# A change to a kernel

A Trainium2 kernel in Tile. Each change is traced through the code before it is run; then its result is given, and at the end why.

## The inputs

From the reference program:

~~~python
kernel_name = 'mk_prb_d1_jaxref_r4_2cd30c'
def setup_inputs(seed: int=0):
    np.random.seed(seed)
    _w = jnp.asarray
    def _L0_attn_setup():
        import jax, jax.numpy as jnp
        import numpy as np
        NUM_HEADS = 16
        HIDDEN = 256
        HEAD_DIM = HIDDEN // NUM_HEADS
        B, L = (1, 512)
        key = jax.random.key(seed)
        ks = jax.random.split(key, 5)
        scale = 1.0 / np.sqrt(HIDDEN)
        x = jax.random.normal(ks[0], (B, L, HIDDEN), dtype=jnp.float32)
        Wq = jax.random.normal(ks[1], (HIDDEN, HIDDEN), dtype=jnp.float32) * scale
        Wk = jax.random.normal(ks[2], (HIDDEN, HIDDEN), dtype=jnp.float32) * scale
        Wv = jax.random.normal(ks[3], (HIDDEN, HIDDEN), dtype=jnp.float32) * scale
        Wo = jax.random.normal(ks[4], (HIDDEN, HIDDEN), dtype=jnp.float32) * scale
        return {'x': x, 'Wq': Wq, 'Wk': Wk, 'Wv': Wv, 'Wo': Wo}
    _L0_attn_in = _L0_attn_setup()
    def _L0_ffn_setup():
        import jax, jax.numpy as jnp
        import numpy as np
        B, S, H, I, E, TOP_K = (1, 512, 256, 512, 8, 2)
        key = jax.random.key(seed)
        ks = jax.random.split(key, 6)
        x = jax.random.normal(ks[0], (B, S, H), dtype=jnp.float32)
        Wr = jax.random.normal(ks[1], (H, E), dtype=jnp.float32) * (1.0 / np.sqrt(H))
        br = jnp.zeros((E,), dtype=jnp.float32)
        W1 = jax.random.normal(ks[2], (E, H, I), dtype=jnp.float32) * (1.0 / np.sqrt(H))
        W3 = jax.random.normal(ks[3], (E, H, I), dtype=jnp.float32) * (1.0 / np.sqrt(H))
        W2 = jax.random.normal(ks[4], (E, I, H), dtype=jnp.float32) * (1.0 / np.sqrt(I))
        return {'x': x, 'Wr': Wr, 'br': br, 'W1': W1, 'W3': W3, 'W2': W2}
    _L0_ffn_in = _L0_ffn_setup()
    _d = {'L0_attn_x': _L0_attn_in['x'], 'L0_attn_Wq': _L0_attn_in['Wq'], 'L0_attn_Wk': _L0_attn_in['Wk'], 'L0_attn_Wv': _L0_attn_in['Wv'], 'L0_attn_Wo': _L0_attn_in['Wo'], 'L0_ffn_Wr': _L0_ffn_in['Wr'], 'L0_ffn_br': _L0_ffn_in['br'], 'L0_ffn_W1': _L0_ffn_in['W1'], 'L0_ffn_W3': _L0_ffn_in['W3'], 'L0_ffn_W2': _L0_ffn_in['W2']}
    _x0 = _d['L0_attn_x']
    _d['L0_attn_x'] = jax.random.normal(jax.random.fold_in(jax.random.key(seed), 1), (8, 1024, 256), dtype=_x0.dtype)
    del _x0
    return _d
~~~

## The kernel

This version passes the check below. Parts that the changes do not touch are left out, as marked.

~~~python
from contextlib import ExitStack
import concourse.bass as bass
import concourse.tile as tile
from concourse import mybir
from concourse._compat import with_exitstack
from concourse.masks import make_identity
F32 = mybir.dt.float32
I32 = mybir.dt.int32
AF = mybir.ActivationFunctionType
ALU = mybir.AluOpType
AX = mybir.AxisListType
P = 128
HEADS = 16
HD = 16
HALF = P // HD
PAIR = 2 * HD
EPS_NORM = 1e-5
EPS_DEN = 1e-6
@with_exitstack
def tile_attention_moe(
# ... lines 21 to 29 left out
    w1: bass.AP,
    w3: bass.AP,
    w2: bass.AP,
    out: bass.AP,
):
    nc = tc.nc
    B, L, H = x.shape
    E, _, I = w1.shape
    KC = H // P
    IC = I // P
    TB = 512
    NCH = TB // P
    N = B * L
    NBLK = N // TB
    BLK_PER_SEQ = L // TB
    NT = N // P
# ... lines 46 to 56 stand in the diff
    dram = ctx.enter_context(tc.tile_pool(name="dram", bufs=1, space=bass.MemoryType.DRAM))
    one = ctx.enter_context(tc.tile_pool(name="one", bufs=1))
    two = ctx.enter_context(tc.tile_pool(name="two", bufs=2))
    four = ctx.enter_context(tc.tile_pool(name="four", bufs=4))
    masked = ctx.enter_context(tc.tile_pool(name="masked", bufs=8))
# ... lines 62 to 82 stand in the diff
    wr_sb = const.tile([P, KC, E], F32, name="wr_sb")
    br_sb = const.tile([P, E], F32, name="br_sb")
    nc.scalar.dma_start(out=wr_sb, in_=wr.rearrange("(k p) e -> p k e", p=P))
    nc.scalar.dma_start(out=br_sb, in_=br.partition_broadcast(P))
    nc.scalar.dma_start(out=wq_sb, in_=wqT.rearrange("(k p) o -> p k o", p=P))
    nc.scalar.dma_start(out=wkv_sb[:, :, 0, :], in_=wkT.rearrange("(k p) o -> p k o", p=P))
    nc.scalar.dma_start(out=wkv_sb[:, :, 1, :], in_=wvT.rearrange("(k p) o -> p k o", p=P))
    nc.scalar.dma_start(out=wo_sb, in_=woT.rearrange("(k p) o -> p k o", p=P))
    ident = const.tile([P, P], F32, name="ident")
    make_identity(nc, ident)
    causal = const.tile([P, P], F32, name="causal")
    nc.gpsimd.memset(causal, 1.0)
    nc.gpsimd.affine_select(
        out=causal, in_=causal, pattern=[[1, P]], compare_op=ALU.is_ge,
        fill=0.0, base=0, channel_multiplier=-1,
    )
    before = const.tile([P, P], F32, name="before")
# ... lines 100 to 104 left out
    ones = const.tile([P, P], F32, name="ones")
    nc.gpsimd.memset(ones, 1.0)
    own = const.tile([P, HALF], F32, name="own")
    nc.gpsimd.memset(own, 1.0)
    nc.gpsimd.affine_select(
        out=own, in_=own, pattern=[[-HD, HALF]], compare_op=ALU.is_ge,
        fill=0.0, base=0, channel_multiplier=1,
    )
    nc.gpsimd.affine_select(
        out=own, in_=own, pattern=[[HD, HALF]], compare_op=ALU.is_ge,
        fill=0.0, base=HD - 1, channel_multiplier=-1,
    )
    def iota(name, n, step, base, mult):
        it = const.tile([P, n], F32, name=name)
        nc.gpsimd.iota(
            it, pattern=[[step, n]], base=base, channel_multiplier=mult,
# ... lines 121 to 127 stand in the diff
    for j in range(2):
        nc.gpsimd.iota(
            entry[:, bass.ts(j, NT), 0], pattern=[[P, NT]], base=1, channel_multiplier=1,
            allow_small_or_imprecise_dtypes=True,
        )
    count = f_one.tile([P, E, 1], F32, name="count")
    nc.gpsimd.iota(
        count[:, :, 0], pattern=[[N, E]], base=0, channel_multiplier=0,
        allow_small_or_imprecise_dtypes=True,
    )
    neg_half = const.tile([P, NCH], F32, name="neg_half")
    nc.gpsimd.memset(neg_half, -0.5)
    par = const.tile([P, 2], F32, name="par")
    nc.vector.tensor_reduce(
        par, own.rearrange("p (r a) -> p a r", a=2), op=ALU.add, axis=AX.X
    )
    heads = const.tile([P, P], F32, name="heads")
# ... lines 145 to 192 stand in the diff
                nc.tensor.transpose(
# ... lines 194 to 203 stand in the diff
                nc.tensor.matmul(
                    lg_ps[:, c, :], lhsT=xnT[:, k, bass.ts(c, P)], rhs=wr_sb[:, k, :],
                    start=(k == 0), stop=(k == KC - 1),
                )
        nc.vector.tensor_tensor(
# ... lines 209 to 225 stand in the diff
        for j in range(2):
            best.append(f_two.tile([P, n], F32, tag=f"best{j}", name="best"))
            nc.vector.tensor_reduce(best[j], lg, op=ALU.max, axis=AX.X)
            same = work("same", n, E)
            nc.vector.tensor_tensor(
                same, lg, best[j].unsqueeze(2).to_broadcast([P, n, E]), ALU.is_equal
            )
            nc.vector.tensor_tensor(same, same, desc_b, ALU.mult)
            first = work("first", n)
            nc.vector.tensor_reduce(first, same, op=ALU.max, axis=AX.X)
            hits.append(f_two.tile([P, n, E], F32, tag=f"hit{j}", name="hit"))
            nc.vector.tensor_tensor(
                hits[j], desc_b, first.unsqueeze(2).to_broadcast([P, n, E]), ALU.is_equal
            )
            if j == 0:
                rest = work("rest", n, E)
# ... lines 242 to 255 left out
        tot = f_two.tile([P, E, n], F32, tag="tot", name="tot")
        nc.vector.tensor_copy(tot, cnt_ps[:, 1])
        pos = f_two.tile([P, E, n], F32, tag="pos", name="pos")
        reset = new[:, :, 0:n]
        if n < MOST:
            reset = f_one.tile([P, E, n], F32, tag="reset", name="reset")
            nc.vector.tensor_copy(reset, new[:, :, 0:n])
        nc.vector.tensor_tensor_scan(
            pos.rearrange("p e t -> p (e t)"), reset.rearrange("p e t -> p (e t)"),
            tot.rearrange("p e t -> p (e t)"), 0.0, ALU.mult, ALU.add,
        )
        nc.vector.tensor_tensor(tot, pos, tot, ALU.subtract)
        nc.vector.tensor_tensor(tot, tot, count.to_broadcast([P, E, n]), ALU.add)
        nc.vector.tensor_tensor(count, count, pos[:, :, n - 1 : n], ALU.add)
        nc.vector.tensor_tensor(pos, cnt_ps[:, 0], tot, ALU.add)
# ... lines 271 to 277 stand in the diff
        nc.vector.tensor_tensor(diff, best[1], best[0], ALU.subtract)
        nc.scalar.activation(diff, diff, AF.Exp)
        den2 = work("den2", n)
        nc.vector.tensor_scalar(den2, diff, 1.0, None, ALU.add)
        wt = work("wt", n)
        nc.vector.reciprocal(wt, den2)
        nc.vector.tensor_copy(entry[:, tiles, 1], wt)
# ... lines 285 to 291 stand in the diff
            i = j * NT + T
            nc.gpsimd.indirect_dma_start(
                out=maps_d[(2 * T + j) % MAPS][:, :],
                out_offset=bass.IndirectOffsetOnAxis(ap=slot_i[:, i : i + 1], axis=0),
                in_=entry[:, i, :], in_offset=None,
            )
        del unmapped[:n]
    def other_tokens():
        rank_ps = ps_y.tile([P, 2, E], F32, tag="y", name="rank_ps")
        nc.tensor.matmul(
            rank_ps.rearrange("p t e -> p (t e)"), lhsT=before,
            rhs=others.rearrange("p t e -> p (t e)"), start=True, stop=False,
            skip_group_check=True,
        )
        nc.tensor.matmul(
            rank_ps[:, 1, :], lhsT=ones, rhs=others[:, 0, :], start=False, stop=True,
            skip_group_check=True,
        )
        rank = f_one.tile([P, 2, E], F32, name="rank")
        nc.vector.tensor_copy(rank, rank_ps)
        other = f_one.tile([P, E], F32, name="other")
# ... lines 313 to 319 stand in the diff
                )
                nc.tensor.matmul(
                    num_ps[:, e : e + 1], lhsT=at, rhs=entry[:, T, 0:1],
                    start=(T == 0), stop=(T == 1),
# ... lines 324 to 416 stand in the diff
        nc.scalar.activation(neg[:, :n], neg[:, :n], AF.Exp, scale=-1.0)
        nc.vector.scalar_tensor_tensor(dst, z, 0.0, neg[:, :n], ALU.max, ALU.add)
    def own_v(va, c, a, b):
        pairs = va[:, c, a:b].rearrange("p g s d -> p g (s d)")
# ... lines 421 to 436 stand in the diff
            for k in range(KC):
                nc.tensor.matmul(
                    z, lhsT=wq_sb[:, k, bass.ts(o, P)], rhs=xnT[:, k, :],
                    start=(k == 0), stop=(k == KC - 1),
                )
            elu1(qT[:, o, :], z, TB)
            for a in range(2):
                nc.scalar.mul(qm[:, o, a, :], qT[:, o, :], par[:, a : a + 1])
            yield
        for c in range(NCH):
            z = ps_mm.tile([P, 2, H], F32, tag="mm", name="zkv")
            for k in range(KC):
                nc.tensor.matmul(
                    z.rearrange("p a h -> p (a h)"),
                    lhsT=xnT[:, k, bass.ts(c, P)],
# ... lines 452 to 460 left out
        fresh = t % BLK_PER_SEQ == 0
        qks = []
        for o in range(KC):
            tp = ps_t.tile([P, TB], F32, tag="t", name="tp")
# ... lines 465 to 485 left out
    def scores(t, c):
        qT, qm, kT, kn, va, rden = blocks[t]
        first = t % BLK_PER_SEQ == 0 and c == 0
        last = t % BLK_PER_SEQ == BLK_PER_SEQ - 1 and c == NCH - 1
        span = bass.ts(c, P)
        s_ps = [ps_mm.tile([P, KC, 2, P], F32, tag="mm", name="s_ps") for r in range(4)]
        for hh in range(KC):
            for r in range(4):
                rows = slice(32 * r, 32 * r + 32)
# ... lines 495 to 519 left out
    def weigh(t, c, s_sb, before_c):
        qT, qm, kT, kn, va, rden = blocks[t]
        first = t % BLK_PER_SEQ == 0 and c == 0
        span = bass.ts(c, P)
        o_ps = ps_t.tile([P, KC, P], F32, tag="t", name="o_ps")
        if not first:
            for hh in range(KC):
                nc.tensor.matmul(
                    o_ps[:, hh, :], lhsT=before_c[:, hh, :], rhs=qT[:, hh, span],
                    start=(hh == 0), stop=False, skip_group_check=True,
                )
        for hh in range(KC):
            for a in range(2):
                for r in range(4):
                    nc.tensor.matmul(
                        o_ps[32 * r : 32 * r + 32, hh, :],
                        lhsT=va[:, c, 4 * hh + r, a, :],
                        rhs=s_sb[r][:, 2 * hh + a, :],
                        start=(first and a == 0), stop=(a == 1), skip_group_check=True,
                    )
        oT = two.tile([P, KC, P], F32, tag="oT", name="oT")
        nc.vector.scalar_tensor_tensor(
            oT, rden[:, :, span], 1.0 / EPS_DEN, o_ps, ALU.min, ALU.mult
# ... lines 543 to 594 stand in the diff
        waiting = scores(t, 0)
        yield
        for c in range(NCH):
# ... lines 598 to 640 stand in the diff
        for k in range(KC):
# ... lines 642 to 658 stand in the diff
        for s in range(2):
            ps = ps_mm.tile([P, IC, P], F32, tag="mm", name="gu_ps")
            for i in range(IC):
                for k in range(KC):
                    nc.tensor.matmul(
                        ps[:, i, :], lhsT=w13[:, s, k, bass.ts(i, P)], rhs=xgT[j][:, k, :],
# ... lines 665 to 694 stand in the diff
            ffn_weights(j + 2)
        if j < NF:
            ffn_hidden(j)
        if j + 1 < NF:
# ... lines 699 to 739 stand in the diff
    import concourse.bacc as _bacc
    import concourse.tile as _tile
    from concourse import mybir as _mybir
    from concourse.bass_utils import run_bass_kernel_spmd as _run
    given = {
        "x": inputs["L0_attn_x"],
        "wqT": _np.asarray(inputs["L0_attn_Wq"]).T,
        "wkT": _np.asarray(inputs["L0_attn_Wk"]).T,
        "wvT": _np.asarray(inputs["L0_attn_Wv"]).T,
        "woT": _np.asarray(inputs["L0_attn_Wo"]).T,
# ... lines 750 to 753 left out
        "w2": inputs["L0_ffn_W2"],
# ... lines 755 to 757 left out
    for name, a in given.items():
        a = _np.ascontiguousarray(a)
        arrays[f"in_{name}_dram"] = a
        args.append(nc.dram_tensor(f"in_{name}_dram", a.shape, _mybir.dt.from_np(a.dtype), kind="ExternalInput").ap())
    shape, dtype = _OUT
    args.append(nc.dram_tensor("out_0_dram", shape, _mybir.dt.from_np(_np.dtype(dtype)), kind="ExternalOutput").ap())
# ... lines 764 to 767 left out
~~~

## The check

Each version is built for the chip and then run in the instruction-level simulator with its race detector on. The run must end, and the outputs must be finite and agree with the reference within bounds. A version can fail by a data race, a semaphore race, a deadlock, NaN or inf, wrong values, a read of memory that it has not written, or a refusal by the build. The simulator fills memory that was never written with NaN and refuses most reads of bytes that still belong to an earlier tile. Tile gives a tile its slot at its first write; tiles of one tag take their slots in the order in which the code first writes them, while other ready work may be reordered; a deadlock over slots is found when the kernel is built. The race detector takes semaphore waits and drains, with what follows from them, as order. Queue order serves between TensorE's matmuls and transposes, except in the row-tile case below; on another engine it does not order a compute instruction's write after an earlier compute instruction's read, whatever the distance. It also counts as data races, when nothing orders them, two engines on one PSUM bank and 32-partition quadrant, reads included; two matmuls from different row tiles of one tiling mode into one bank and quadrant; and two Pool instructions in which different Q7 cores both read or both write the same 16 partitions, the cores being counted from each operand's start partition. A wait on an engine's compute instruction covers its earlier compute instructions. Most reads of SBUF or PSUM bytes last written under another tensor's name are refused, padding included.

## Change 1, to the kernel above

~~~diff
--- before.py
+++ after.py
@@ -46,11 +46,15 @@
     NS = 2 * NT
     assert NS == P
     NF = NS + E - 1
-    NFP = NF + 1
+    FB = 4
+    FT = FB * NCH
+    N1 = (2 * FT * P - E * (P - 1) + P - 1) // P
+    N2 = NF - N1
+    assert N2 <= P
     MAPS = 4
     ROWS = N // P
-    MROWS = (E - 1) * ROWS + NFP
-    ROUNDS = {1: 0, 4: 2, 7: 5, 10: 8, 13: 11, 15: 14}
+    MROWS = E * ROWS + P
+    ROUND = 2
     xf = x.flatten_outer_dims().rearrange("(t c p) h -> t p c h", p=P, c=NCH)
     of = out.flatten_outer_dims().rearrange("(t c p) h -> t p c h", p=P, c=NCH)
     const = ctx.enter_context(tc.tile_pool(name="const", bufs=1))
@@ -62,21 +66,32 @@
     ps_mm = ctx.enter_context(tc.tile_pool(name="ps_mm", bufs=4, space=bass.MemoryType.PSUM))
     ps_y = ctx.enter_context(tc.tile_pool(name="ps_y", bufs=2, space=bass.MemoryType.PSUM))
     ps_t = ctx.enter_context(tc.tile_pool(name="ps_t", bufs=2, space=bass.MemoryType.PSUM))
-    front = ctx.enter_context(ExitStack())
-    f_one = front.enter_context(tc.tile_pool(name="f_one", bufs=1))
-    f_two = front.enter_context(tc.tile_pool(name="f_two", bufs=2))
-    f_three = front.enter_context(tc.tile_pool(name="f_three", bufs=3))
-    f_four = front.enter_context(tc.tile_pool(name="f_four", bufs=4))
+    f_one = ctx.enter_context(tc.tile_pool(name="f_one", bufs=1))
+    f_two = ctx.enter_context(tc.tile_pool(name="f_two", bufs=2))
+    f_x = ctx.enter_context(tc.tile_pool(name="f_x", bufs=3))
+    early = ctx.enter_context(ExitStack())
+    e_one = early.enter_context(tc.tile_pool(name="e_one", bufs=1))
+    e_two = early.enter_context(tc.tile_pool(name="e_two", bufs=2))
+    xn1_d = dram.tile([FT * P, H], F32, name="xn1_d")
     xn_d = dram.tile([N, H], F32, name="xn_d")
     xnT_d = dram.tile([NBLK, P, KC * TB], F32, name="xnT_d")
     maps_d = [dram.tile([MROWS * P, 2], F32, name=f"map{i}_d") for i in range(MAPS)]
+    xn1_f = xn1_d.rearrange("(t c p) h -> t p c h", p=P, c=NCH)
     xn_f = xn_d.rearrange("(t c p) h -> t p c h", p=P, c=NCH)
     out_rows = out.flatten_outer_dims()
+    xbs = {}
+    for t in range(FB):
+        xbs[t] = e_one.tile([P, NCH, H], F32, name=f"xb{t}")
+        nc.sync.dma_start(out=xbs[t], in_=xf[t])
     def load_x(t):
-        xb = f_four.tile([P, NCH, H], F32, tag="xb", name=f"xb{t}")
-        nc.sync.dma_start(out=xb, in_=xf[t])
-        return xb
-    xbs = {t: load_x(t) for t in range(3)}
+        xbs[t] = f_x.tile([P, NCH, H], F32, tag="xb", name=f"xb{t}")
+        nc.scalar.dma_start(out=xbs[t], in_=xf[t])
+    w2_sb = const.tile([P, E * IC * H], F32, name="w2_sb")
+    w2_v = w2_sb.rearrange("p (e c h) -> p e c h", e=E, c=IC)
+    for e in range(E):
+        last_w2 = nc.sync.dma_start(
+            out=w2_v[:, e], in_=w2[e].rearrange("(c p) h -> p c h", p=P)
+        )
     wq_sb = const.tile([P, KC, H], F32, name="wq_sb")
     wkv_sb = const.tile([P, KC, 2, H], F32, name="wkv_sb")
     wo_sb = const.tile([P, KC, H], F32, name="wo_sb")
@@ -121,7 +136,7 @@
             allow_small_or_imprecise_dtypes=True,
         )
         return it
-    cols = iota("cols", NFP, 1, 0, 0)
+    cols = iota("cols", P, 1, 0, 0)
     desc = iota("desc", E, -1, E, 0)
     row = iota("row", 1, 0, 0, 1)
     entry = const.tile([P, NS, 2], F32, name="entry")
@@ -145,48 +160,65 @@
     nc.vector.tensor_copy(
         heads.rearrange("p (h d) -> p h d", d=HD), own.unsqueeze(2).to_broadcast([P, HALF, HD])
     )
-    vas = []
-    for pool in (const, f_one):
-        vas.append(pool.tile([P, NCH, HALF, 2, PAIR], F32, name="va"))
-        nc.gpsimd.memset(vas[-1], 0.0)
-    blank = f_one.tile([P, MROWS * 2], F32, name="blank")
-    nc.vector.memset(blank, 0.0)
-    for i in range(MAPS):
-        nc.sync.dma_start(out=maps_d[i].rearrange("(p s) w -> p (s w)", p=P), in_=blank)
+    va = const.tile([P, NCH, HALF, 2, PAIR], F32, name="va")
+    nc.gpsimd.memset(va, 0.0)
+    blank = f_one.tile([P, MROWS // 2], F32, name="blank")
+    nc.gpsimd.memset(blank, 0.0)
     causal_b = causal.unsqueeze(1).to_broadcast([P, 4, P])
     heads_b = heads.unsqueeze(1).to_broadcast([P, KC, P])
     lg_all = f_one.tile([P, NT, E], F32, name="lg_all")
-    def moments(t):
-        xb = xbs[t]
-        st = f_three.tile([P, NCH, 6], F32, tag="st", name="st")
-        mv = f_three.tile([P, NCH, 2], F32, tag="mv", name="mv")
-        for c in range(NCH):
-            nc.vector.bn_stats(st[:, c, :], xb[:, c, :])
-            nc.vector.bn_aggr(mv[:, c, :], st[:, c, :])
-        ve = f_three.tile([P, NCH], F32, tag="ve", name="ve")
-        nc.vector.tensor_scalar(ve, mv[:, :, 1], EPS_NORM, None, ALU.add)
-        less = f_three.tile([P, NCH], F32, tag="less", name="less")
-        nc.vector.tensor_scalar(less, mv[:, :, 0], -1.0, None, ALU.mult)
-        rstd = f_three.tile([P, NCH], F32, tag="rstd", name="rstd")
-        nc.gpsimd.tensor_tensor(rstd, ve, neg_half, ALU.pow)
-        norms[t] = mv, less, rstd
     norms = {}
     turned = {}
+    def moments(t, n):
+        def small(name, *shape, dtype=F32):
+            return f_two.tile([P, n * NCH, *shape], dtype, tag=name, name=name)
+        st = small("st", 6)
+        mv = small("mv", 2)
+        for c in range(n * NCH):
+            nc.vector.bn_stats(st[:, c, :], xbs[t + c // NCH][:, c % NCH, :])
+            nc.vector.bn_aggr(mv[:, c, :], st[:, c, :])
+        v = small("v")
+        nc.vector.tensor_scalar(v, mv[:, :, 1], EPS_NORM, None, ALU.add)
+        if t < FB:
+            y = small("y0")
+            nc.gpsimd.tensor_tensor(y, v, neg_half, ALU.pow)
+        else:
+            half = small("half")
+            nc.vector.tensor_scalar(half, v, -0.5, None, ALU.mult)
+            bits = small("bits", dtype=I32)
+            nc.vector.tensor_scalar(bits, v.bitcast(I32), 1, None, ALU.arith_shift_right)
+            nc.vector.tensor_scalar(bits, bits, -1.0, float(0x5F3759DF), ALU.mult, ALU.add)
+            y = bits.bitcast(F32)
+            for i in range(4):
+                sq = small("sq")
+                nc.vector.tensor_tensor(sq, y, y, ALU.mult)
+                nc.vector.tensor_tensor(sq, sq, half, ALU.mult)
+                y_new = small(f"y{i % 2}")
+                nc.vector.scalar_tensor_tensor(y_new, sq, 1.5, y, ALU.add, ALU.mult)
+                y = y_new
+        less = small("less")
+        nc.vector.scalar_tensor_tensor(less, mv[:, :, 0], -1.0, y, ALU.mult, ALU.mult)
+        for i in range(n):
+            norms[t + i] = less[:, bass.ts(i, NCH)], y[:, bass.ts(i, NCH)]
     def normalise(t):
         xb = xbs.pop(t)
-        mv, less, rstd = norms.pop(t)
-        xn = f_three.tile([P, NCH, H], F32, tag="xn", name="xn")
+        less, rstd = norms.pop(t)
+        xn = f_two.tile([P, NCH, H], F32, tag="xn", name="xn")
         for c in range(NCH):
-            if c % 2:
-                nc.scalar.add(xn[:, c, :], xb[:, c, :], less[:, c : c + 1])
-                nc.scalar.mul(xn[:, c, :], xn[:, c, :], rstd[:, c : c + 1])
+            if t < FB and c % 2 == 0:
+                nc.vector.tensor_scalar(
+                    xn[:, c, :], xb[:, c, :], rstd[:, c : c + 1], less[:, c : c + 1],
+                    ALU.mult, ALU.add,
+                )
             else:
-                nc.vector.tensor_scalar(
-                    xn[:, c, :], xb[:, c, :], mv[:, c, 0:1], rstd[:, c : c + 1],
-                    ALU.subtract, ALU.mult,
-                )
-        nc.sync.dma_start(out=xn_f[t], in_=xn)
-        xnT = f_three.tile([P, KC, TB], F32, tag="xnT", name="xnT")
+                nc.scalar.activation(
+                    xn[:, c, :], xb[:, c, :], AF.Identity, bias=less[:, c : c + 1],
+                    scale=rstd[:, c : c + 1],
+                )
+        if t < FB:
+            nc.scalar.dma_start(out=xn1_f[t], in_=xn)
+        nc.scalar.dma_start(out=xn_f[t], in_=xn)
+        xnT = (two if t == 0 else f_two).tile([P, KC, TB], F32, tag="xnT", name="xnT")
         for k in range(KC):
             tp = ps_t.tile([P, TB], F32, tag="t", name="tp")
             for c in range(NCH):
@@ -194,10 +226,11 @@
                     tp[:, bass.ts(c, P)], xn[:, c, bass.ts(k, P)], ident
                 )
             nc.scalar.copy(xnT[:, k, :], tp)
-        nc.scalar.dma_start(out=xnT_d[t], in_=xnT.rearrange("p k l -> p (k l)"))
+        if t > 0:
+            nc.scalar.dma_start(out=xnT_d[t], in_=xnT.rearrange("p k l -> p (k l)"))
         turned[t] = xnT
     def logits(t):
-        xnT = turned.pop(t)
+        xnT = turned[t]
         lg_ps = ps_y.tile([P, NCH, E], F32, tag="y", name="lg_ps")
         for c in range(NCH):
             for k in range(KC):
@@ -209,17 +242,18 @@
             lg_all[:, bass.ts(t, NCH), :], lg_ps,
             br_sb.unsqueeze(1).to_broadcast([P, NCH, E]), ALU.add,
         )
-    MOST = 3 * NCH
+    MOST = FT
     new = f_one.tile([P, E, MOST], F32, name="new")
     nc.gpsimd.memset(new, 1.0)
     nc.gpsimd.memset(new[:, :, 0:1], 0.0)
     slot_i = f_one.tile([P, NS], I32, name="slot_i")
+    slot_f = e_one.tile([P, 2, FT], F32, name="slot_f")
     others = f_one.tile([P, 2, E], F32, name="others")
     def route(a, b):
         n = (b - a) * NCH
         tiles = slice(a * NCH, b * NCH)
         def work(name, *shape):
-            return f_three.tile([P, *shape], F32, tag=f"w{len(shape)}", name=name)
+            return f_two.tile([P, *shape], F32, tag=f"w{len(shape)}", name=name)
         desc_b = desc.unsqueeze(1).to_broadcast([P, n, E])
         lg = lg_all[:, tiles, :]
         hits, best = [], []
@@ -271,7 +305,7 @@
         for j in range(2):
             mine = work("mine", n, E)
             nc.vector.tensor_tensor(mine, pos.rearrange("p e t -> p t e"), hits[j], ALU.mult)
-            slot = work("slot", n)
+            slot = slot_f[:, j, :] if a == 0 else work("slot", n)
             nc.vector.tensor_reduce(slot, mine, op=ALU.add, axis=AX.X)
             nc.vector.tensor_copy(slot_i[:, j * NT + a * NCH : j * NT + b * NCH], slot)
         diff = work("diff", n)
@@ -285,7 +319,9 @@
         nc.vector.tensor_tensor(
             entry[:, NT + a * NCH : NT + b * NCH, 1], diff, wt, ALU.mult
         )
-        unmapped.extend((T, j) for T in range(a * NCH, b * NCH) for j in range(2))
+        for T in range(a * NCH, b * NCH):
+            turned.pop(T // NCH, None)
+            unmapped.extend((T, j) for j in range(2))
     unmapped = []
     def to_maps(n):
         for T, j in unmapped[:n]:
@@ -313,7 +349,7 @@
         num_ps = ps_y.tile([P, E], F32, tag="y", name="num_ps")
         for e in range(E):
             for T in range(2):
-                at = f_three.tile([P, P], F32, tag="at", name="at")
+                at = f_two.tile([P, P], F32, tag="at", name="at")
                 nc.vector.tensor_scalar(
                     at, cols[:, 0:P], rank[:, T, e : e + 1], others[:, T, e : e + 1],
                     ALU.is_equal, ALU.mult,
@@ -324,93 +360,152 @@
                 )
         nc.vector.tensor_copy(other, num_ps)
         return other
-    def sizes():
-        rows_i = f_one.tile([P, E], I32, name="rows_i")
-        size = f_one.tile([P, E], F32, name="size")
+    def sizes(up):
+        rows_i = f_two.tile([P, E], I32, tag="rows_i", name="rows_i")
+        size = f_two.tile([P, E], F32, tag="size", name="size")
         nc.vector.tensor_scalar(size, desc, float(N), float(-E * N), ALU.mult, ALU.add)
         nc.vector.tensor_tensor(size, count[:, :, 0], size, ALU.add)
-        nc.vector.tensor_scalar(rows_i, size, float(P - 1), None, ALU.add)
+        nc.vector.tensor_scalar(rows_i, size, float(P - 1 if up else 0), None, ALU.add)
         nc.vector.tensor_scalar(rows_i, rows_i, 7, None, ALU.arith_shift_right)
-        rows = f_one.tile([P, E], F32, name="rows")
+        rows = f_two.tile([P, E], F32, tag="rows", name="rows")
         nc.vector.tensor_copy(rows, rows_i)
-        upto = f_one.tile([P, E], F32, name="upto")
+        return rows
+    def add_up(rows, name):
+        upto = f_one.tile([P, E], F32, name=name)
         nc.vector.tensor_tensor_scan(
             upto, ones[:, 0:1].to_broadcast([P, E]), rows, 0.0, ALU.mult, ALU.add
         )
-        room = f_one.tile([P, E], F32, name="room")
-        nc.vector.tensor_scalar(room, rows, -1.0, float(ROWS), ALU.mult, ALU.add)
-        where_i = []
-        for i in range(2):
-            j_at = f_one.tile([P, 1], F32, name="j_at")
-            nc.vector.tensor_scalar(j_at, row, float(i * P), None, ALU.add)
-            done = f_one.tile([P, E - 1], F32, name="done")
-            nc.vector.tensor_scalar(
-                done, upto[:, 0 : E - 1], j_at[:, 0:1], None, ALU.is_le
-            )
-            nc.vector.tensor_tensor(done, done, room[:, 0 : E - 1], ALU.mult)
-            where = f_one.tile([P, 1], F32, name="where")
-            nc.vector.tensor_reduce(where, done, op=ALU.add, axis=AX.X)
-            where_i.append(const.tile([P, 1], I32, name=f"where{i}"))
-            nc.vector.tensor_tensor(where_i[i], where, j_at, ALU.add)
-        past = f_one.tile([P, NFP, E - 1], F32, name="past")
+        return upto
+    def experts_of(upto, n, pool, tag, name):
+        past = pool.tile([P, n, E - 1], F32, tag=tag, name="past")
         nc.vector.tensor_tensor(
-            past, cols.unsqueeze(2).to_broadcast([P, NFP, E - 1]),
-            upto[:, 0 : E - 1].unsqueeze(1).to_broadcast([P, NFP, E - 1]), ALU.is_ge,
-        )
-        te = f_one.tile([P, NFP], F32, name="te")
+            past, cols[:, 0:n].unsqueeze(2).to_broadcast([P, n, E - 1]),
+            upto[:, 0 : E - 1].unsqueeze(1).to_broadcast([P, n, E - 1]), ALU.is_ge,
+        )
+        te = f_one.tile([P, n], F32, name=f"te{name}")
         nc.vector.tensor_reduce(te, past, op=ALU.add, axis=AX.X)
-        te_i = const.tile([P, NFP], I32, name="te_i")
-        nc.vector.tensor_copy(te_i[0:1, :], te[0:1, :])
+        te_i = const.tile([1, n], I32, name=f"te_i{name}")
+        nc.vector.tensor_copy(te_i, te[0:1, :])
+        return past, te, te_i
+    def first_batch():
+        upto = add_up(sizes(False), "upto1")
+        nc.vector.tensor_scalar(upto, upto, float(N1), None, ALU.min)
+        taken = f_one.tile([P, E], F32, name="taken")
+        nc.vector.tensor_copy(taken[:, 0:1], upto[:, 0:1])
+        nc.vector.tensor_tensor(taken[:, 1:E], upto[:, 1:E], upto[:, 0 : E - 1], ALU.subtract)
+        past, _, te_i = experts_of(upto, N1, e_one, "past", "1")
+        room = e_one.tile([P, E], F32, name="room1")
+        nc.vector.tensor_scalar(room, taken, -1.0, float(ROWS), ALU.mult, ALU.add)
+        nc.vector.tensor_tensor(
+            past, past, room[:, 0 : E - 1].unsqueeze(1).to_broadcast([P, N1, E - 1]), ALU.mult
+        )
+        where = e_one.tile([P, N1], F32, name="where1")
+        nc.vector.tensor_reduce(where, past, op=ALU.add, axis=AX.X)
+        nc.vector.tensor_tensor(where, where, cols[:, 0:N1], ALU.add)
+        row_i = e_one.tile([P, 2, FT], I32, name="row_i")
+        nc.vector.tensor_scalar(
+            row_i, slot_i.rearrange("p (j t) -> p j t", j=2)[:, :, 0:FT], 7, None,
+            ALU.arith_shift_right,
+        )
+        row_f = e_one.tile([P, 2, FT], F32, name="row_f")
+        nc.vector.tensor_copy(row_f, row_i)
+        place = e_one.tile([P, 2, FT], F32, name="place")
+        nc.vector.scalar_tensor_tensor(
+            place.rearrange("p j t -> p (j t)"), row_f.rearrange("p j t -> p (j t)"), float(-P),
+            slot_f.rearrange("p j t -> p (j t)"), ALU.mult, ALU.add,
+        )
+        ps = ps_y.tile([P, 2, N1], F32, tag="y", name="first_ps")
+        part = FT // 2
+        for j in range(2):
+            for a in (0, part):
+                span = slice(a, a + part)
+                at = e_two.tile([P, part, P], F32, tag="at_place", name="at_place")
+                nc.vector.tensor_tensor(
+                    at, cols.unsqueeze(1).to_broadcast([P, part, P]),
+                    place[:, j, span].unsqueeze(2).to_broadcast([P, part, P]), ALU.is_equal,
+                )
+                of_row = e_two.tile([P, part, N1], F32, tag="of_row", name="of_row")
+                nc.vector.tensor_tensor(
+                    of_row, where.unsqueeze(1).to_broadcast([P, part, N1]),
+                    row_f[:, j, span].unsqueeze(2).to_broadcast([P, part, N1]), ALU.is_equal,
+                )
+                held = e_two.tile([P, part, 2, N1], F32, tag="held", name="held")
+                for w in range(2):
+                    nc.vector.tensor_tensor(
+                        held[:, :, w, :], of_row,
+                        entry[:, j * NT + a : j * NT + a + part, w].unsqueeze(2)
+                        .to_broadcast([P, part, N1]), ALU.mult,
+                    )
+                for i in range(part):
+                    nc.tensor.matmul(
+                        ps.rearrange("p w n -> p (w n)"), lhsT=at[:, i, :],
+                        rhs=held[:, i].rearrange("p w n -> p (w n)"),
+                        start=(j == 0 and a == 0 and i == 0),
+                        stop=(j == 1 and a == part and i == part - 1),
+                    )
+        slots = const.tile([P, 2, N1], F32, name="slots1")
+        nc.vector.tensor_copy(slots, ps)
+        src_i = const.tile([P, N1], I32, name="src1_i")
+        nc.vector.tensor_scalar(src_i, slots[:, 0], -1.0, None, ALU.add)
+        return taken, (xn1_d, te_i, slots, src_i, src_i)
+    def second_batch(taken, other):
+        rows = sizes(True)
+        left = f_one.tile([P, E], F32, name="left")
+        nc.vector.tensor_tensor(left, rows, taken, ALU.subtract)
+        upto = add_up(left, "upto2")
+        _, te, te_i = experts_of(upto, N2, f_x, "xb", "2")
+        room = f_one.tile([P, E - 1], F32, name="room2")
+        nc.vector.tensor_scalar(
+            room, rows[:, 0 : E - 1], -1.0, float(ROWS), ALU.mult, ALU.add
+        )
+        nc.vector.tensor_tensor(room, room, taken[:, 1:E], ALU.add)
+        done = f_one.tile([P, E - 1], F32, name="done")
+        nc.vector.tensor_scalar(done, upto[:, 0 : E - 1], row[:, 0:1], None, ALU.is_le)
+        nc.vector.tensor_tensor(done, done, room, ALU.mult)
+        where = f_one.tile([P, 1], F32, name="where2")
+        nc.vector.tensor_reduce(where, done, op=ALU.add, axis=AX.X)
+        nc.vector.tensor_tensor(where, where, row, ALU.add)
+        where_i = f_one.tile([P, 1], I32, name="where_i")
+        nc.vector.tensor_tensor(where_i, where, taken[:, 0:1], ALU.add)
         short = f_one.tile([P, E], F32, name="short")
         nc.vector.tensor_scalar(short, rows, 1.5, None, ALU.is_lt)
         fill = f_one.tile([P, E], F32, name="fill")
         nc.vector.tensor_scalar(fill, other, -1.0, row[:, 0:1], ALU.add, ALU.subtract)
         nc.vector.tensor_tensor(fill, fill, short, ALU.mult)
         nc.vector.tensor_scalar(fill, fill, row[:, 0:1], 1.0, ALU.add, ALU.add)
-        fills = const.tile([P, NFP], F32, name="fills")
-        nc.vector.memset(fills, 0.0)
+        fills = f_one.tile([P, N2], F32, name="fills")
         for e in range(E):
-            mine = f_two.tile([P, NFP], F32, tag="mine", name="mine")
+            mine = f_two.tile([P, N2], F32, tag="mine", name="mine")
+            if e == 0:
+                mine = fills
             nc.vector.tensor_scalar(
                 mine, te, float(e), fill[:, e : e + 1], ALU.is_equal, ALU.mult
             )
-            nc.vector.tensor_tensor(fills, fills, mine, ALU.add)
-        return where_i, te_i, fills
-    def read_maps():
-        got = [
-            one.tile([n, MAPS, 2 * P], F32, tag=tag, name="got")
-            for n, tag in ((P, "qm"), (NFP - P, "kn"))
-        ]
-        for k in range(2):
-            n = (P, NFP - P)[k]
-            for i in range(MAPS):
-                nc.gpsimd.indirect_dma_start(
-                    out=got[k][:, i, :], out_offset=None,
-                    in_=maps_d[i].rearrange("(r p) w -> r (p w)", p=P),
-                    in_offset=bass.IndirectOffsetOnAxis(ap=where_i[k][0:n, :], axis=0),
-                )
-        tp = ps_t.tile([P, 2, NFP], F32, tag="t", name="map_t")
-        for k in range(2):
-            n = (P, NFP - P)[k]
-            for i in range(1, MAPS):
-                nc.vector.tensor_tensor(
-                    got[k][:, 0, :], got[k][:, 0, :], got[k][:, i, :], ALU.add
-                )
-            pair = got[k][:, 0, :].rearrange("r (p w) -> r p w", w=2)
-            for w in range(2):
-                nc.tensor.transpose(
-                    tp[:, w, k * P : k * P + n], pair[:, :, w], ident[0:n, 0:n]
-                )
-        slots = const.tile([P, 2, NFP], F32, name="slots")
+            if e > 0:
+                nc.vector.tensor_tensor(fills, fills, mine, ALU.add)
+        got = f_x.tile([N2, MAPS, 2 * P], F32, tag="xb", name="got")
+        for i in range(MAPS):
+            nc.gpsimd.indirect_dma_start(
+                out=got[:, i, :], out_offset=None,
+                in_=maps_d[i].rearrange("(r p) w -> r (p w)", p=P),
+                in_offset=bass.IndirectOffsetOnAxis(ap=where_i[0:N2, :], axis=0),
+            )
+        for i in range(1, MAPS):
+            nc.vector.tensor_tensor(got[:, 0, :], got[:, 0, :], got[:, i, :], ALU.add)
+        pair = got[:, 0, :].rearrange("r (p w) -> r p w", w=2)
+        tp = ps_t.tile([P, 2, N2], F32, tag="t", name="map_t")
+        for w in range(2):
+            nc.tensor.transpose(tp[:, w, :], pair[:, :, w], ident[0:N2, 0:N2])
+        slots = const.tile([P, 2, N2], F32, name="slots2")
         nc.vector.tensor_copy(slots, tp)
-        src_i = const.tile([P, NFP], I32, name="src_i")
+        src_i = const.tile([P, N2], I32, name="src2_i")
         nc.vector.tensor_scalar(src_i, slots[:, 0], -1.0, 0.0, ALU.add, ALU.max)
-        empty = one.tile([P, NFP], F32, tag="kT", name="empty")
+        empty = f_one.tile([P, N2], F32, name="empty")
         nc.vector.tensor_scalar(empty, slots[:, 0], 0.5, None, ALU.is_lt)
         nc.vector.tensor_tensor(empty, empty, fills, ALU.mult)
-        dst_i = const.tile([P, NFP], I32, name="dst_i")
+        dst_i = const.tile([P, N2], I32, name="dst2_i")
         nc.vector.scalar_tensor_tensor(dst_i, slots[:, 0], -1.0, empty, ALU.add, ALU.add)
-        return slots, src_i, dst_i
+        return xn_d, te_i, slots, src_i, dst_i
     def elu1(dst, z, n):
         neg = two.tile([P, TB], F32, tag="neg", name="neg")
         nc.scalar.activation(neg[:, :n], z, AF.Relu, scale=-1.0)
@@ -421,16 +516,17 @@
         return pairs.rearrange("p g (q d) -> p g q d", d=HD)[:, :, 0:4:3, :]
     sums = [None]
     blocks = {}
-    def project(t, which=0):
-        pool = (one, f_one)[which]
-        xnT = two.tile([P, KC, TB], F32, tag="xnT", name="xnT")
-        nc.sync.dma_start(out=xnT.rearrange("p k l -> p (k l)"), in_=xnT_d[t])
-        qT = pool.tile([P, KC, TB], F32, tag="qT", name="qT")
-        qm = pool.tile([P, KC, 2, TB], F32, tag="qm", name="qm")
-        kn = pool.tile([P, NCH, H], F32, tag="kn", name="kn")
-        kT = pool.tile([P, KC, TB], F32, tag="kT", name="kT")
-        rden = pool.tile([P, KC, TB], F32, tag="rden", name="rden")
-        va = vas[which]
+    def project(t):
+        if t == 0:
+            xnT = turned[0]
+        else:
+            xnT = two.tile([P, KC, TB], F32, tag="xnT", name="xnT")
+            nc.sync.dma_start(out=xnT.rearrange("p k l -> p (k l)"), in_=xnT_d[t])
+        qT = one.tile([P, KC, TB], F32, tag="qT", name="qT")
+        qm = one.tile([P, KC, 2, TB], F32, tag="qm", name="qm")
+        kn = one.tile([P, NCH, H], F32, tag="kn", name="kn")
+        kT = one.tile([P, KC, TB], F32, tag="kT", name="kT")
+        rden = one.tile([P, KC, TB], F32, tag="rden", name="rden")
         blocks[t] = qT, qm, kT, kn, va, rden
         for o in range(KC):
             z = ps_mm.tile([P, TB], F32, tag="mm", name="zq")
@@ -543,52 +639,21 @@
         )
         return oT
     ats = {}
-    def attend(t, c, oT, fresh):
+    def attend(t, c, oT):
         if c == 0:
-            ats[t] = two.tile([P, NCH, H], F32, tag="at", name=f"at{t}")
-            if fresh:
-                nc.sync.dma_start(out=ats[t], in_=xf[t])
+            ats[t] = one.tile([P, NCH, H], F32, tag="at", name=f"at{t}")
         a_ps = ps_y.tile([P, H], F32, tag="y", name="a_ps")
         for hh in range(2):
-            ins = nc.tensor.matmul(
+            nc.tensor.matmul(
                 a_ps, lhsT=oT[:, hh, :], rhs=wo_sb[:, hh, :],
                 start=(hh == 0), stop=(hh == 1),
             )
         at = ats[t]
-        if fresh:
-            last_add[0] = nc.vector.tensor_tensor(at[:, c, :], a_ps, at[:, c, :], ALU.add)
-        else:
-            nc.scalar.copy(at[:, c, :], a_ps)
-        last_ps[0] = ins
+        nc.scalar.copy(at[:, c, :], a_ps)
         if c == NCH - 1:
-            if fresh:
-                nc.sync.dma_start(out=of[t], in_=at)
-            else:
-                nc.gpsimd.dma_start(out=of[t], in_=at, accum_op=ALU.add)
+            nc.gpsimd.dma_start(out=of[t], in_=at, accum_op=ALU.add)
             del ats[t], blocks[t]
-    last_add, last_ps = [None], [None]
-    def paired_blocks(n):
-        yield from project(0)
-        waiting = scores(0, 0)
-        for t in range(n):
-            following = project(t + 1, (t + 1) % 2) if t + 1 < n else iter(())
-            for c in range(NCH):
-                if c + 1 < NCH:
-                    coming = scores(t, c + 1)
-                elif t + 1 < n:
-                    coming = scores(t + 1, 0)
-                else:
-                    coming = None
-                yield
-                oT = weigh(*waiting)
-                yield
-                for _ in range((4, 3, 3, 1)[c]):
-                    if next(following, 0) is None:
-                        yield
-                attend(t, c, oT, True)
-                yield
-                waiting = coming
-    def block_steps(t, fresh):
+    def block_steps(t):
         for i, _ in enumerate(project(t)):
             if i in (1, 3, 5, 7):
                 yield
@@ -598,43 +663,51 @@
             coming = scores(t, c + 1) if c + 1 < NCH else None
             oT = weigh(*waiting)
             yield
-            attend(t, c, oT, fresh)
+            attend(t, c, oT)
             if c in (0, 2):
                 yield
             waiting = coming
-    FB = 4
-    FIRST = 5
-    pieces = paired_blocks(FB)
-    moments(0)
-    moments(1)
-    for t in range(NBLK):
-        if t + 3 < NBLK:
-            xbs[t + 3] = load_x(t + 3)
-        if t + 2 < NBLK:
-            moments(t + 2)
-        to_maps(9)
+    STEPS = 11
+    steps_made = [0]
+    def attention():
+        for t in range(NBLK):
+            yield from block_steps(t)
+    steps = attention()
+    def attend_upto(n):
+        while steps_made[0] < min(n, NBLK * STEPS):
+            next(steps)
+            steps_made[0] += 1
+    for t in range(FB):
+        moments(t, 1)
+    for t in range(FB):
         normalise(t)
-        for u in (t - 1, t) if t == NBLK - 1 else (t - 1,):
-            if u >= 0:
-                logits(u)
-            if u in ROUNDS:
-                route(ROUNDS[u], u + 1)
-        if t >= 4:
-            next(pieces)
-            next(pieces)
-        if t == 5:
-            other = other_tokens()
-    to_maps(NS)
-    where_i, te_i, fills = sizes()
+    for t in range(FB, FB + 3):
+        load_x(t)
+    for t in range(FB):
+        logits(t)
+    attend_upto(2)
+    route(0, FB)
+    taken, first = first_batch()
+    attend_upto(4)
+    early.close()
+    ffn2 = ctx.enter_context(tc.tile_pool(name="ffn2", bufs=2))
+    ffn3 = ctx.enter_context(tc.tile_pool(name="ffn3", bufs=3))
+    ffn4 = ctx.enter_context(tc.tile_pool(name="ffn4", bufs=4))
+    ffn8 = ctx.enter_context(tc.tile_pool(name="ffn8", bufs=8))
+    batches = [first, None]
     xg = {}
     xgT = {}
     ws = {}
     hs = {}
+    ys = {}
+    def of_tile(j):
+        return (*batches[0], j) if j < N1 else (*batches[1], j - N1)
     def ffn_load(j):
+        rows, _, _, src_i, _, i = of_tile(j)
         xg[j] = ffn4.tile([P, H], F32, tag="xg", name="xg")
         nc.gpsimd.indirect_dma_start(
-            out=xg[j], out_offset=None, in_=xn_d[:, :],
-            in_offset=bass.IndirectOffsetOnAxis(ap=src_i[:, j : j + 1], axis=0),
+            out=xg[j], out_offset=None, in_=rows[:, :],
+            in_offset=bass.IndirectOffsetOnAxis(ap=src_i[:, i : i + 1], axis=0),
         )
     def ffn_turn(j):
         tp = ps_t.tile([P, KC, P], F32, tag="t", name="xg_t")
@@ -642,17 +715,21 @@
             nc.tensor.transpose(tp[:, k, :], xg.get(j)[:, bass.ts(k, P)], ident)
         xgT[j] = ffn2.tile([P, KC, P], F32, tag="xgT", name="xgT")
         nc.scalar.copy(xgT[j], tp)
+    def expert_of(j, engine):
+        _, te_i, _, _, _, i = of_tile(j)
+        return nc.values_load(
+            te_i[0:1, i : i + 1], engines=[engine], min_val=0, max_val=E - 1,
+            skip_runtime_bounds_check_because="a count of E - 1 comparisons",
+        )
     def ffn_weights(j):
-        e = nc.values_load(
-            te_i[0:1, j : j + 1], engines=[mybir.EngineType.SP], min_val=0, max_val=E - 1,
-            skip_runtime_bounds_check_because="a count of E - 1 comparisons",
-        )
+        e = expert_of(j, mybir.EngineType.SP)
         ws[j] = ffn3.tile([P, 2, KC, I], F32, tag="w13", name="w13")
         for s, w in enumerate((w1, w3)):
-            nc.sync.dma_start(
+            ins = nc.sync.dma_start(
                 out=ws[j][:, s],
                 in_=w[bass.ds(e, 1)].rearrange("a (k p) i -> p (a k) i", p=P),
             )
+        return ins
     def ffn_hidden(j):
         w13 = ws.pop(j)
         gu = []
@@ -665,30 +742,31 @@
                         start=(k == 0), stop=(k == KC - 1),
                     )
             gu.append(ps)
-        hT = ffn3.tile([P, IC, P], F32, tag="hT", name="hT")
+        hT = ffn2.tile([P, IC, P], F32, tag="hT", name="hT")
         nc.scalar.activation(hT, gu[0], AF.Silu)
         nc.vector.tensor_tensor(hT, gu[1], hT, ALU.mult)
         hs[j] = hT
     def ffn_out(j):
+        _, _, slots, _, _, k = of_tile(j)
         hT = hs.pop(j)
-        e = nc.values_load(
-            te_i[0:1, j : j + 1], engines=[mybir.EngineType.PE], min_val=0, max_val=E - 1,
-            skip_runtime_bounds_check_because="a count of E - 1 comparisons",
-        )
+        e = expert_of(j, mybir.EngineType.PE)
         y_ps = ps_y.tile([P, H], F32, tag="y", name="y_ps")
         for i in range(IC):
             nc.tensor.matmul(
                 y_ps, lhsT=hT[:, i, :], rhs=w2_sb[:, bass.ds(e * (IC * H) + i * H, H)],
                 start=(i == 0), stop=(i == IC - 1),
             )
-        y = ffn3.tile([P, H], F32, tag="y", name="y")
-        nc.vector.tensor_scalar(y, y_ps, slots[:, 1, j : j + 1], None, ALU.mult)
+        ys[j] = ffn8.tile([P, H], F32, tag="y", name="y")
+        nc.vector.tensor_scalar(ys[j], y_ps, slots[:, 1, k : k + 1], None, ALU.mult)
+    def ffn_store(j):
+        _, _, _, _, dst_i, i = of_tile(j)
         nc.gpsimd.indirect_dma_start(
             out=out_rows,
-            out_offset=bass.IndirectOffsetOnAxis(ap=dst_i[:, j : j + 1], axis=0),
-            in_=y, in_offset=None, compute_op=ALU.add,
-        )
-    def ffn_step(j):
+            out_offset=bass.IndirectOffsetOnAxis(ap=dst_i[:, i : i + 1], axis=0),
+            in_=ys.pop(j), in_offset=None, compute_op=ALU.add,
+        )
+    stored = [0]
+    def ffn_step(j, behind):
         if j + 3 < NF:
             ffn_load(j + 3)
         if j + 2 < NF:
@@ -699,41 +777,52 @@
             ffn_turn(j + 1)
         if j > 0:
             ffn_out(j - 1)
-    for _ in pieces:
-        pass
-    front.close()
-    ffn2 = ctx.enter_context(tc.tile_pool(name="ffn2", bufs=2))
-    ffn3 = ctx.enter_context(tc.tile_pool(name="ffn3", bufs=3))
-    ffn4 = ctx.enter_context(tc.tile_pool(name="ffn4", bufs=4))
-    experts = ctx.enter_context(tc.tile_pool(name="experts", bufs=1))
-    w2_sb = experts.tile([P, E * IC * H], F32, name="w2_sb")
-    w2_v = w2_sb.rearrange("p (e c h) -> p e c h", e=E, c=IC)
-    for e in range(E):
-        nc.sync.dma_start(out=w2_v[:, e], in_=w2[e].rearrange("(c p) h -> p c h", p=P))
-    for t in range(FB, FIRST):
-        for _ in block_steps(t, True):
-            pass
-    for t in range(FIRST, NBLK):
-        nc.sync.dma_start(out=of[t], in_=xf[t])
-    with tc.issue_after(last_add[0].ins), tc.issue_after(last_ps[0].ins):
-        slots, src_i, dst_i = read_maps()
+        for _ in range(2):
+            if stored[0] < j - behind:
+                ffn_store(stored[0])
+                stored[0] += 1
     for j in range(3):
         ffn_load(j)
     for j in range(2):
-        ffn_weights(j)
-    STEPS = 11
-    made = 0
-    total = (NBLK - FIRST) * STEPS
-    n = 0
-    for t in range(FIRST, NBLK):
-        for _ in block_steps(t, False):
-            n += 1
-            while made < NF and made < n * NF / total:
-                if made == 0:
-                    ffn_turn(0)
-                ffn_step(made)
-                made += 1
-    ffn_step(NF)
+        last_w = ffn_weights(j)
+    for i in range(MAPS):
+        with tc.issue_after(last_w.ins):
+            nc.sync.dma_start(
+                out=maps_d[i].rearrange("(p a s) w -> p a (s w)", p=P, a=4),
+                in_=blank.unsqueeze(1).to_broadcast([P, 4, MROWS // 2]),
+            )
+    ffn_turn(0)
+    LATE = 6
+    READ = 19
+    AHEAD = 3 + 12
+    for j in range(NF + 1):
+        t = FB + j
+        if t < NBLK:
+            if j % 2 == 0:
+                moments(t, 2)
+            normalise(t)
+            if t + 3 < NBLK:
+                load_x(t + 3)
+            logits(t)
+            if (j + 1) % ROUND == 0:
+                route(t + 1 - ROUND, t + 1)
+            if j == 0:
+                other = other_tokens()
+        to_maps(8)
+        if j == READ:
+            batches[1] = second_batch(taken, other)
+        if j < READ:
+            attend_upto(4 + j * (AHEAD - 4) // READ)
+        else:
+            attend_upto(AHEAD + (NBLK * STEPS - AHEAD) * (j - READ + 1) // (NF - READ - 3))
+        ffn_step(j, LATE if j < N1 else 0)
+        if j < 4:
+            for i in range(4):
+                with tc.issue_after(last_w.ins):
+                    nc.sync.dma_start(out=of[4 * j + i], in_=xf[4 * j + i])
+    while stored[0] < NF:
+        ffn_store(stored[0])
+        stored[0] += 1
 _OUT = ((8, 1024, 256), "float32")
 def kernel(**inputs):
     import numpy as _np
~~~

### Trace

1. The diff, hunk by hunk.
- Constants: N = 8192, NT = 64, NF = 135, FB = 4, FT = 16, N1 = (4096 − 1016 + 127)//128 = 25, N2 = 110, MROWS = 640.
- Pools: `f_one`, `f_two` now live to the end; new `f_x` (3 bufs), `e_one`, `e_two` (closed early). `w2_sb` moves to `const` and is loaded at the start.
- `cols` is 128 wide; one `va`; `blank` is [P, 320].
- `moments(t, n)`: Pool pow for t < 4, otherwise a bit seed with four Newton steps on VectorE.
- `normalise` writes `xn1_d`; xnT for t = 0 comes from `two`; `logits` no longer pops.
- `route`: MOST = 16, `work` moves from `f_three` to `f_two`, `slot_f` added.
- `first_batch`, `second_batch` are new; `past` and `got` use tag "xb".
- `attend` always accumulates into `of[t]`; `ffn_store` is delayed; new main loop.

2. Tag "w1" in `route`, now with 2 slots. `work(name, n)` gives tag "w1". The printed tail:
`diff = work("diff", n)`, written by `tensor_tensor(diff, best[1], best[0], subtract)`, then Exp in place.
`den2 = work("den2", n)`, written from `diff`.
`wt = work("wt", n)`, written by `nc.vector.reciprocal(wt, den2)`.
Later `tensor_tensor(entry[:, NT + a*NCH : NT + b*NCH, 1], diff, wt, ALU.mult)`.
For `route(0, 4)`: `first` (j = 0) takes slot A, `first` (j = 1) slot B; both are released after `hits[j]`. Lines 242 to 255 are left out and may add short-lived w1 tiles. With a == 0 `slot` is `slot_f`, not w1. Then `diff` takes one slot and `den2` the other. Can `wt` get a slot at `reciprocal(wt, den2)`? `den2` is read by that same instruction, so it is still held. `diff` is held until the multiply `diff * wt`, which reads `wt` and so needs the reciprocal done. Three tiles are live at once and two slots exist. With `f_three` three slots were exactly enough. The diff header shows `return f_two.tile([P, *shape], F32, tag=f"w{len(shape)}", name=name)` and `f_two` has `bufs=2`. The write of `wt` waits for a release that depends on that write. This is a cycle over slots, on the first `route` call, independent of schedule.

3. Tag "w2" in `route`, also 2 slots. j = 0: `same` (A), released after `tensor_reduce(first, same)`; `rest` (B) presumably becomes `lg` for j = 1 (the assignment is in the lines left out). j = 1: `same` takes A while `rest` is read: two live, which fits. Further w2 tiles in lines 242 to 255 cannot be seen. `mine` twice afterwards, each released by its reduce.

4. xnT slots before that point. `normalise(0)` puts xnT in `two`; t = 1, 2 fill the two `f_two` "xnT" slots; t = 3 needs a third. xnT(1) is read by its store to `xnT_d[1]` and by `logits(1)`, which the code writes later but which is another tag's work and may be moved up. `logits(1)` needs a "y" PSUM slot after `logits(0)`, whose inputs are ready. The `tp` tiles of `normalise(3)` hold "t" slots until the copy, and `logits` does not use "t". No cycle is forced here, since `logits(1)` depends on nothing from block 3.

5. `two` tag "xnT": xnT(0) is read by `logits(0)` and `project(0)`; `project(1)` takes the second slot. `turned[0]` is still present at `attend_upto(2)`, which precedes `route(0, FB)` and its `turned.pop`. The generator binds `xnT` at its first step, so the name is safe.

6. `moments` tags in `f_two`. For t = 0..3, tags "y0" and "less" have two slots and four tiles are written before any `normalise`. y0(2) waits for `normalise(0)` to finish reading y0(0), which depends only on block 0; reordering resolves it. In the Newton loop: `bits` → y0 → y1 → y0 → y1; each `y_new` reads the other tag, and each tag holds at most two tiles. The integer step `bits * -1.0 + 0x5F3759DF` computes in fp32, which the Trainium skill page "VectorE: DVE Perf Modes" says is exact only below 2^24; the loss is about 2^7 in the low bits of a seed with a few percent error, and four iterations remove it.

7. Tag "xb" in `f_x`, 3 slots. Blocks 4, 5, 6 are loaded; j = 0 has `moments(4, 2)` reading 4 and 5, `normalise(4)` frees one, block 7 loads. j = 2: `moments(6, 2)` reads 6 and 7, both loaded. The last load is block 15 at t = 12; j = 10 reads 14 and 15. `past` is 110 × 7 × 4 = 3080 bytes and `got` is 4 × 256 × 4 = 4096 bytes, within the 4096-byte slot, at j = 19 when all blocks are released.

8. SBUF. `w2_sb` is 8 × 4 × 256 × 4 = 32 KiB for the whole kernel; `ffn3` "w13" is 3 × 8 KiB; `one` holds 4 + 8 + 4 + 4 + 4 + 4 = 28 KiB; `f_two` xn and xnT 16 KiB; `f_x` 12 KiB; `ffn8` 8 KiB; weights 8 KiB; `va` 8 KiB; `e_one` 16 KiB plus `e_two` about 13 KiB end early. The `masked`, `four` tiles lie in lines left out, so the total cannot be formed; the visible part is well under 208 KiB.

9. Map counts. Entries to scatter: 2 × 64 = 128; `to_maps(8)` per trip gives 128 by j = 15; the last route runs at j = 11; all are written before READ = 19. The blanking DMAs precede the loop in program order and cover 128 × 4 × 320 = 640 × 128 × 2 values, the whole map.

10. Output seeding. `of[0..15]` are copied from `xf` at j = 0..3. The first `ffn_store` needs `stored < j − 6`, so j = 7. `attend_upto(4 + j*11//19)`: step 11 is reached at j = 13, and the accumulate of block 0 comes at step 12, after seeding. PSUM `first_ps` is 2 × 25 fp32 and `map_t` 2 × 110, each within one bank.

11. Weighing. Steps 4 to 10 close or raise nothing certain. Step 2 shows `diff`, `den2` and `wt` live together in a tag with two slots, on printed lines, at the first `route`. A refusal for space could come earlier but no visible sum supports it. The forecast is a slot deadlock found when the kernel is built.

Verdict before the run: it deadlocks (chance of passing: 3 in 100).

### Result

The version deadlocked.

~~~text
DeadlockException: Deadlock detected!
Tile reset_1243 (needed by I-1244, InstTensorCopy from kernel.py::296) is waiting for a slot of tag 'reset' (without tag= or offset=, a tile's tag is its name) of pool 'f_one' (bufs=1); all of that tag's slots are held by reset_899.
Tile wt_455 (needed by I-456, InstReciprocal from kernel.py::317) is waiting for a slot of tag 'w1' of pool 'f_two' (bufs=2); all of that tag's slots are held by den2_453, diff_450.
Tile xnT_4502 (needed by I-4503, InstDMACopy from kernel.py::524) is waiting for a slot of tag 'xnT' (without tag= or offset=, a tile's tag is its name) of pool 'two' (bufs=2); all of that tag's slots are held by xnT_2920, xnT_3805.
Tile at_place_522 (needed by I-523, InstTensorTensor from kernel.py::423) is waiting for a slot of tag 'at_place' (without tag= or offset=, a tile's tag is its name) of pool 'e_two' (bufs=2); all of that tag's slots are held by at_place_492, at_place_507.
Tile of_row_524 (needed by I-525, InstTensorTensor from kernel.py::428) is waiting for a slot of tag 'of_row' (without tag= or offset=, a tile's tag is its name) of pool 'e_two' (bufs=2); all of that tag's slots are held by of_row_494, of_row_509.
Tile xb9_1066 (needed by I-1067, InstDMACopy from kernel.py::88) is waiting for a slot of tag 'xb' of pool 'f_x' (bufs=3); all of that tag's slots are held by xb6_327, xb7_707, xb8_859.
Tile xn_1046 (needed by I-1047, InstActivation from kernel.py::214) is waiting for a slot of tag 'xn' (without tag= or offset=, a tile's tag is its name) of pool 'f_two' (bufs=2); all of that tag's slots are held by xn_687, xn_839.
If the tiles on a line above must be live at the same time, raise bufs= for their tag or give some of them another tag.
  line 853, in kernel: with _tile.TileContext(nc) as tc:
~~~

## Trying a fix

Step 2 found this fault. The message's `wt_455`, needed by `InstReciprocal` I-456, is its third live tile; `den2_453` and `diff_450` are the two holders in `w1` of `f_two` (bufs=2). A separate tag for `wt` supplies the missing slot.

~~~diff
--- before.py
+++ after.py
@@ -314,5 +314,5 @@
         den2 = work("den2", n)
         nc.vector.tensor_scalar(den2, diff, 1.0, None, ALU.add)
-        wt = work("wt", n)
+        wt = f_two.tile([P, n], F32, tag="wt", name="wt")
         nc.vector.reciprocal(wt, den2)
         nc.vector.tensor_copy(entry[:, tiles, 1], wt)
~~~

With its own tag, `wt` no longer waits for `den2` or `diff`, so the reciprocal can run and both `w1` slots are released. The added tag needs only 128 bytes per partition before padding. The waits on `reset`, `at_place`, `of_row`, `xn` and `xb` likely follow from the unfinished first route. A later slot cycle or a race in the long new loop may still have been hidden, which keeps the chance moderate. Chance of passing: 77 in 100.

The patched version passed the check.

The pass, in the simulator and not on a chip, confirms that the separate tag cures the slot cycle; no visible overlap is given up, and `work` stays in `f_two`. It does not prove the output complete: `while steps_made[0] < min(n, NBLK * STEPS):` still stops before the last `attend` of block 15, so its accumulate is never issued. That place also needs mending; the bounds evidently did not catch it.

## Why change 1 failed

The rule comes from the code and the message: a tag needs as many slots as it has tiles that must be live at once, here 3 against 2. Before the change, `f_three` with `bufs=3` protected the same lines.

A second fault shows on printed lines and outlives the pass. A generator runs the code after a `yield` only at the following `next`. `block_steps` can yield at most 4 + 1 + 4 + 2 = 11 times, and `attend_upto` asks for 16 × 11 = 176 calls of `next(steps)`. Part of `project` is left out, but fewer yields would have ended the passing build with `StopIteration`, so all 176 calls succeeded. The last of them therefore stops before `attend(t, c, oT)` for c = 3 of block 15, and `of[15]` gets no attention sum. One more `next(steps, None)` at the end would issue it.

On a chip the slot cycle has no counterpart, because the build refuses the version first.

On a chip. The build stops while the instructions are being ordered, so no program exists and nothing reaches a chip.

The trace in hindsight. Step 2 decided it, on printed lines alone.

Step 8 counts only the four `xb` tiles of `e_one`; its other printed tiles, from `slot_f` to `place`, add 1344 bytes before padding. Step 1 is false for one tile: the `past` of `first_batch` has tag "past" in `e_one`, and only the `past` of `second_batch` has tag "xb". Step 10 placed the accumulate of block 0 at step 12 but missed that the accumulate of block 15 would need step 177, which `attend_upto` does not take, in the patched version either.

Step 3 rested on left-out lines for "w2", and step 8 could not form the total; the patched version keeps "w2" at two slots and was not refused for space. Steps 4 and 6 relied on reordering; the patched version keeps those pools, and its pass supports them.

To carry over. When a change gives a shared tag fewer slots or more tiles, count the tiles of that tag live at each first write, including inputs of the writing instruction and tiles read again later together with its output. More of them than slots is a deadlock where none can be released without that write.
